# A change to a kernel

A Trainium2 kernel in raw Bass. Each change is traced through the code before it is run; then its result is given, and at the end why.

## The inputs

The reference program's inputs, by name, type and shape:

~~~text
x: float32 [2, 1024, 256]
ctx_1024: float32 [2, 77, 256]
g_xattn: float32 [1]
g_ffn: float32 [1]
L0_xattn_Wq: float32 [256, 256]
L0_xattn_bq: float32 [256]
L0_xattn_Wk: float32 [256, 256]
L0_xattn_bk: float32 [256]
L0_xattn_Wv: float32 [256, 256]
L0_xattn_bv: float32 [256]
L0_ffn_gamma: float32 [256]
L0_ffn_beta: float32 [256]
L0_ffn_router_w: float32 [8, 256]
L0_ffn_W1: float32 [8, 256, 1024]
L0_ffn_W2: float32 [8, 1024, 256]
~~~

## The kernel

This version passes the check below. Parts that the changes do not touch are left out, as marked.

~~~python
from contextlib import ExitStack
import concourse.bass as bass
from concourse import mybir
ALU = mybir.AluOpType
ACT = mybir.ActivationFunctionType
AX = mybir.AxisListType
F32, F16, BF16, I32 = mybir.dt.float32, mybir.dt.float16, mybir.dt.bfloat16, mybir.dt.int32
P = 128
B, S, D = 2, 1024, 256
C = 77
KD = D // P
NT = B * S // P
G = 4
NG = NT // G
E, H = 8, 1024
HC = H // P
TOP = 2
PAIRS = TOP * NT
TILES = (TOP * B * S + E * (P - 1)) // P
# ... lines 20 to 33 stand in the diff
        def sb(name, shape, dt=F32):
            return stack.enter_context(nc.sbuf_tensor(name, shape, dt))
        def sem(name):
            return stack.enter_context(nc.semaphore(name))
        u_rows = nc.dram_tensor("u_rows", [B * S, D], F32, kind="Internal").ap()
        y_rows = nc.dram_tensor("y_rows", [TRASH + 3 * P, D], F32, kind="Internal").ap()
        ps = stack.enter_context(nc.psum_tensor("ps", [P, 8, 512], F32))
        w_hi = sb("w_hi", [P, NW * CHUNK], F16)
        w_lo = sb("w_lo", [P, NW * CHUNK], F16)
        stage = sb("stage", [P, NSTAGE, CHUNK])
        xs = sb("xs", [P, NT, D])
# ... lines 45 to 51 stand in the diff
        pr = view(5120, 2 * G * C).rearrange("p (n i c) -> p n i c", n=2, i=G)
        pT = view(5760, 512)
        late_hi = w_hi[:, (NW - 2) * CHUNK:].bitcast(F32)
        late_lo = w_lo[:, (NW - 2) * CHUNK:].bitcast(F32)
        wq_sb = late_lo[:, 0:512].rearrange("p (k n) -> p k n", k=KD)
        wk_sb = late_lo[:, 512:1024].rearrange("p (k n) -> p k n", k=KD)
# ... lines 58 to 63 stand in the diff
        at_tile = view(0, PAIRS * TILES // 2, BF16).rearrange("p (k t a) -> p k t a", k=TOP, t=NT)
        coded = view(640, PAIRS * 2 * TILES // 2, BF16).rearrange("p (k t c a) -> p k t c a", k=TOP, t=NT, c=2)
        at_lane = view(1920, PAIRS * P // 2, BF16).rearrange("p (n b) -> p n b", n=PAIRS)
        tot = view(3968, E * NT).rearrange("p (e t) -> p e t", e=E)
        cum = view(4096, E * NT).rearrange("p (e t) -> p e t", e=E)
        pos = view(4224, NT * E).rearrange("p (t e) -> p t e", e=E)
        picked = view(4352, PAIRS * E).rearrange("p (k t e) -> p k t e", k=TOP, t=NT)
        ecmp = view(4608, TILES * E)[0:1].rearrange("p (a e) -> p a e", a=TILES)
        slot = view(4920, 3 * PAIRS).rearrange("p (n c) -> p n c", n=3)
        slot_i = view(5016, 3 * PAIRS, I32).rearrange("p (n c) -> p n c", n=3)
        code = view(5112, 2 * TILES).rearrange("p (n c) -> p n c", n=2)
        dstf = view(5190, 2 * TILES).rearrange("p (n c) -> p n c", n=2)
        etab_f = view(5268, TILES)[0:1]
        ug = view(0, 3 * D).rearrange("p (s d) -> p s d", s=3)
        xf = view(768, D).rearrange("p (k t) -> p k t", k=KD)
        xh = view(1024, 3 * D // 2, F16).rearrange("p (s k t) -> p s k t", s=3, k=KD)
        xl = view(1408, 3 * D // 2, F16).rearrange("p (s k t) -> p s k t", s=3, k=KD)
        hs = view(1792, H)
        hh = view(2816, H // 2, F16)
        hl = view(3328, H // 2, F16)
        ys = view(3840, 3 * D).rearrange("p (s d) -> p s d", s=3)
        ident = sb("ident", [P, P])
        before = sb("before", [P, P], BF16)
        ones_b = sb("ones_b", [P, P], BF16)
        ones_f = sb("ones_f", [P, P])
        lane_no = sb("lane_no", [P, P], BF16)
        tile_no = sb("tile_no", [P, TILES])
        choice_lane = sb("choice_lane", [P, TOP])
# ... lines 92 to 113 stand in the diff
        sel = sb("sel", [P, TOP, NT, E])
        sel_sum = sb("sel_sum", [P, NT * E], BF16)
        edge = sb("edge", [P, E + 1])
        ecnt = sb("ecnt", [P, 4, E])
        ecnt_i = sb("ecnt_i", [P, 2, E], I32)
        dst = sb("dst", [P, TILES], I32)
        src = sb("src", [P, TILES], I32)
        etab = sb("etab", [1, TILES], I32)
# ... lines 122 to 141 stand in the diff
        scattered = [sem(f"scattered{s}") for s in range(3)]
        uT_ready, xf_made, xh_made, x_ready = sem("uT_ready"), sem("xf_made"), sem("xh_made"), sem("x_ready")
        h_ready, silu_done, hT_ready = sem("h_ready"), sem("silu_done"), sem("hT_ready")
        hh_made, split_done = sem("hh_made"), sem("split_done")
# ... lines 146 to 153 stand in the diff
        y_view = y_rows[0:TRASH].rearrange("(k p t) d -> k p t d", k=TOP, p=P)
        def group(ap, g):
            return ap[g // 2, :, G * (g % 2):G * (g % 2) + G, :]
        def weight_source(n):
            e = n // 2
            if n % 2 == 0:
                return w1[e].rearrange("(k p) n -> p k n", p=P)
# ... lines 161 to 173 stand in the diff
            ap = flat[:, 1024 * n:1024 * n + 1024] if n < 6 else view(1024 * (n - 6), 1024)
            return ap.rearrange("p (i d) -> p i d", i=G)
        block = stack.enter_context(nc.Block())
        @block.sync
# ... lines 178 to 196 stand in the diff
                if n >= NSTAGE:
                    sp.wait_ge(w_hi_made, n - NSTAGE + 1)
                    sp.wait_ge(w_lo_made, n - NSTAGE + 1)
                shape = "p (k n) -> p k n"
                sp.dma_start(stage[:, n % NSTAGE].rearrange(shape, k=KD if n % 2 == 0 else HC),
                             weight_source(n)).then_inc(w_in[n % NSTAGE], 16)
            for s in range(3):
                sp.wait_ge(scattered[s], 16 * (TILES // 3))
            for g in range(NG):
                for k in range(TOP):
                    sp.dma_start(y_buf(g, k), y_view[k, :, G * g:G * g + G, :]).then_inc(y_in[g], 16)
            for g in range(NG):
                sp.wait_ge(out_made, g + 1)
                sp.dma_start(group(out_view, g), xs[:, G * g:G * g + G, :]).then_inc(out_written, 16)
            sp.wait_ge(out_written, 16 * NG)
        @block.gpsimd
        def _(pool):
            pool.memset(ident[:], 0.0).then_inc(const_chain, 1)
# ... lines 215 to 235 stand in the diff
            pool.affine_select(out=before[:], in_=before[:], compare_op=ALU.is_gt, fill=0.0, base=0,
                               pattern=[[1, P]], channel_multiplier=-1).then_inc(const_made, 1)
            def numbers(ap, pattern, base, channel):
                pool.iota(ap, pattern=pattern, base=base, channel_multiplier=channel,
                          allow_small_or_imprecise_dtypes=True).then_inc(const_made, 1)
            numbers(lane_no[:], [[1, P]], 0, 0)
            numbers(tile_no[:], [[1, TILES]], 0, 0)
            numbers(choice_lane[:], [[P, TOP]], 1, 1)
# ... lines 244 to 254 stand in the diff
                                        in_offset=bass.IndirectOffsetOnAxis(ap=src[:, col:col + 1], axis=0)
                                        ).then_inc(gathered[j % 3], 16)
            for g in range(NG):
                pool.wait_ge(u_written[g], 16)
# ... lines 259 to 269 left out
        def _(act):
            def upper(n):
                act.wait_ge(w_in[n % NSTAGE], 16 * (n // NSTAGE + 1))
                act.activation(w_hi[:, n * CHUNK:(n + 1) * CHUNK], stage[:, n % NSTAGE], ACT.Copy,
                               scale=W_SCALE).then_inc(w_hi_made, 1)
            def copy(to, of):
                act.activation(to, of, ACT.Copy).then_inc(setup_copied, 1)
            def turned_x(g):
# ... lines 278 to 283 stand in the diff
            act.wait_ge(setup_pe, 2)
            copy(wqT, ps[:, 4].rearrange("p (m d) -> p m d", m=KD))
            act.wait_ge(setup_pe, 3)
            act.wait_ge(setup_copied, 1)
            for m in range(KD):
# ... lines 289 to 324 stand in the diff
                for half in range(2):
                    part = slice(512 * half, 512 * half + 512)
                    act.wait_ge(hT_ready, j * 2 + (half + 1))
                    act.activation(hh[:, part], ps[:, 2 + half], ACT.Copy, scale=H_SCALE).then_inc(hh_made, 1)
            def step(j, s, turn):
                if not isinstance(j, int) or j > 0:
                    upper_hidden(j - 1)
                for half in range(2):
                    act.wait_ge(h_ready, j * 2 + (half + 1))
                    act.activation(hs[:, 512 * half:512 * half + 512], ps[:, half], ACT.Silu,
                                   scale=1.0 / (W_SCALE * X_SCALE)).then_inc(silu_done, 1)
                for n in late(j):
                    upper(n)
            tiles_loop(act, step)
            upper_hidden(TILES - 1)
        @block.vector
        def _(dve):
            steps = [0]
            def link(ins):
                steps[0] += 1
                ins.then_inc(dve_step, 1)
                dve.wait_ge(dve_step, steps[0])
            def lower(n):
                dve.wait_ge(w_hi_made, n + 1)
                dve.scalar_tensor_tensor(out=w_lo[:, n * CHUNK:(n + 1) * CHUNK], in0=stage[:, n % NSTAGE],
                                         scalar=W_SCALE, in1=w_hi[:, n * CHUNK:(n + 1) * CHUNK],
                                         op0=ALU.mult, op1=ALU.subtract).then_inc(w_lo_made, 1)
            def moments(g, which):
                for i in range(G):
                    ins = dve.bn_stats(stats[:, i], xs[:, G * g + i])
                link(ins)
                for i in range(G):
                    ins = dve.bn_aggr(mv[:, which, g % 2, i], stats[:, i])
                link(ins)
# ... lines 359 to 372 stand in the diff
                scores = ps[:, 2, 0:G * C].rearrange("p (i c) -> p i c", i=G)
                link(dve.tensor_reduce(small[:, 0], scores, AX.X, ALU.max))
                dve.tensor_tensor(pr[:, g % 2], scores, small[:, 0].unsqueeze(2).to_broadcast([P, G, C]),
                                  ALU.subtract).then_inc(centred, 1)
            def attend(g):
                dve.wait_ge(exped, g + 1)
                link(dve.tensor_reduce(small[:, 1], pr[:, g % 2], AX.X, ALU.add))
                link(dve.reciprocal(small[:, 2], small[:, 1]))
                if g == 0:
                    dve.wait_ge(gates_made, 1)
                link(dve.tensor_scalar(small[:, 3], small[:, 2], tg[:, 0:1], None, ALU.mult))
                dve.wait_ge(attended, g + 1)
                for i in range(G):
                    row = xs[:, G * g + i]
                    ins = dve.scalar_tensor_tensor(out=row, in0=ps[:, 4 + i // 2, D * (i % 2):D * (i % 2) + D],
                                                   scalar=small[:, 3, i:i + 1], in1=row, op0=ALU.mult, op1=ALU.add)
# ... lines 389 to 418 stand in the diff
                link(ins)
                for i in range(G):
                    ins = dve.max_index(top_no[:, G * g + i], top[:, G * g + i], lg[:, i])
                link(ins)
                for k in range(TOP):
                    ins = dve.tensor_tensor(sel[:, k, own], expert_no[:],
                                            top_no[:, own, k:k + 1].to_broadcast([P, G, E]), ALU.is_equal)
                link(ins)
# ... lines 427 to 451 stand in the diff
            link(dve.tensor_copy(tot, ps[:, 7, NT * E:2 * NT * E].rearrange("p (t e) -> p e t", e=E)))
            flat = "p e t -> p (e t)"
            link(dve.tensor_tensor_scan(cum.rearrange(flat), ones_f[:], tot.rearrange(flat), 0.0, ALU.mult, ALU.add))
            link(dve.tensor_copy(edge[:, 1:E + 1], cum[:, :, NT - 1]))
            link(dve.tensor_tensor(ecnt[:, 0], edge[:, 1:E + 1], edge[:, 0:E], ALU.subtract))
            link(dve.tensor_scalar(ecnt_i[:, 0], ecnt[:, 0], float(P - 1), None, ALU.add))
            link(dve.tensor_scalar(ecnt_i[:, 1], ecnt_i[:, 0], 7, None, ALU.arith_shift_right))
            link(dve.tensor_scalar(ecnt[:, 1], ecnt_i[:, 1], 1.0, None, ALU.max))
            link(dve.tensor_tensor_scan(ecnt[:, 2], ones_f[:, 0:E], ecnt[:, 1], 0.0, ALU.mult, ALU.add))
            link(dve.tensor_tensor(ecnt[:, 3], ecnt[:, 2], ecnt[:, 1], ALU.subtract))
            link(dve.scalar_tensor_tensor(out=ecnt[:, 3], in0=ecnt[:, 3], scalar=float(P), in1=edge[:, 0:E],
                                          op0=ALU.mult, op1=ALU.subtract))
            link(dve.tensor_tensor(cum, cum, tot, ALU.subtract))
            link(dve.tensor_tensor(cum, cum, ecnt[:, 3].unsqueeze(2).to_broadcast([P, E, NT]), ALU.add))
            link(dve.tensor_tensor(pos, ps[:, 7, 0:NT * E].rearrange("p (t e) -> p t e", e=E),
                                   cum.rearrange("p e t -> p t e"), ALU.add))
            for k in range(TOP):
                ins = dve.tensor_tensor(picked[:, k], sel[:, k], pos, ALU.mult)
            link(ins)
            link(dve.tensor_reduce(slot[:, 0], picked.rearrange("p k t e -> p (k t) e"), AX.X, ALU.add))
# ... lines 472 to 488 left out
            dve.tensor_tensor(ecmp, tile_no[0:1].unsqueeze(2).to_broadcast([1, TILES, E]),
                              ecnt[0:1, 2].unsqueeze(1).to_broadcast([1, TILES, E]), ALU.is_ge).then_inc(dve_step, 1)
# ... lines 491 to 501 left out
            dve.tensor_scalar(src[:], dst[:], B * S - 1, None, ALU.bitwise_and).then_inc(index_made, 1)
            link(dve.tensor_copy(smx[:, 0], top[:, :, 0]))
            dve.tensor_tensor(top[:], top[:], smx[:, 0].unsqueeze(2).to_broadcast([P, NT, E]), ALU.subtract).then_inc(w_centred, 1)
# ... lines 505 to 511 left out
            def prepare(j, s):
# ... lines 513 to 520 left out
                dve.tensor_tensor(xl[:, s], xf, xh[:, s], ALU.subtract).then_inc(x_ready, 1)
            def evacuate(j, s, turn):
                dve.wait_ge(y_ready, j + 1)
                if not isinstance(turn, int) or turn > 0:
                    dve.wait_ge(scattered[s], turn * 16)
                dve.tensor_copy(ys[:, s], ps[:, 7, 0:D]).then_inc(y_out, 1)
            def lower_hidden(j):
                for half in range(2):
                    part = slice(512 * half, 512 * half + 512)
                    dve.wait_ge(hh_made, j * 2 + (half + 1))
                    dve.scalar_tensor_tensor(out=hl[:, part], in0=ps[:, 2 + half], scalar=H_SCALE, in1=hh[:, part],
                                             op0=ALU.mult, op1=ALU.subtract).then_inc(split_done, 1)
            def step(j, s, turn):
                if not isinstance(j, int) or j > 1:
                    evacuate(j - 2, (s + 1) % 3, turn - (s < 2))
                if not isinstance(j, int) or j > 0:
                    lower_hidden(j - 1)
                prepare(j + 1, (s + 1) % 3)
                for n in late(j):
                    lower(n)
            prepare(0, 0)
            tiles_loop(dve, step)
# ... lines 543 to 548 stand in the diff
                    for i in range(G):
                        row = xs[:, G * g + i]
                        ins = dve.scalar_tensor_tensor(out=row, in0=y_buf(g, k)[:, i], scalar=wts[:, k, G * g + i:G * g + i + 1],
                                                       in1=row, op0=ALU.mult, op1=ALU.add)
                    if k == 0:
                        ins.then_inc(half_done, 1)
                        dve.wait_ge(half_done, g + 1)
# ... lines 556 to 563 stand in the diff
                for b in range(B):
# ... lines 565 to 574 stand in the diff
                    ins = pe.matmul(ps[:, 5, m * B * C:(m + 1) * B * C], wk_sb[:, k, m * P:(m + 1) * P], ctxT[:, k],
                                    start=(k == 0), stop=(k == KD - 1))
# ... lines 577 to 604 stand in the diff
                for i in range(G):
# ... lines 606 to 657 stand in the diff
            for n in range(PAIRS):
                if n % 8 == 0:
                    pe.wait_ge(coded_made, n // 8 + 1)
                ins = pe.matmul(ps[:, 7, 256:256 + 2 * TILES], at_lane[:, n],
                                coded[:, n // NT, n % NT].rearrange("p c a -> p (c a)"),
                                start=(n == 0), stop=(n == PAIRS - 1))
            ins.then_inc(coded_out, 1)
            def turn_rows(j, s, turn):
                pe.wait_ge(gathered[s], (turn + 1) * 16)
                if not isinstance(j, int) or j > 0:
                    pe.wait_ge(x_ready, j)
                for k in range(KD):
                    ins = pe.transpose(ps[:, 6, k * P:(k + 1) * P], ug[:, s, k * P:(k + 1) * P], ident[:])
                ins.then_inc(uT_ready, 1)
            def hidden(j, s, at):
                pe.wait_ge(x_ready, j + 1)
                if j_of(j) is not None:
                    pe.wait_ge(w_lo_made, 2 * min(j_of(j), E - 1) + 2)
# ... lines 676 to 709 left out
            def step(j, s, turn):
                turn_rows(j + 1, (s + 1) % 3, turn + (s == 2))
                if j_of(j) != 0:
                    turn_hidden(j - 1)
                if j_of(j) is None and s == 0:
                    pe.wait_ge(w_lo_made, NW)
                    known["last"] = place(j - 1)
                at = place(j)
                hidden(j, s, at)
                if j_of(j) != 0:
                    back(j - 1, known["last"])
                known["last"] = at
# ... lines 722 to 743 left out
~~~

## The check

Each version is built for the chip and then run in the instruction-level simulator with its race detector on. The run must end, and the outputs must be finite and agree with the reference within bounds. A version can fail by a data race, a semaphore race, a deadlock, NaN or inf, wrong values, a read of memory that it has not written, or a refusal by the build. The simulator fills memory that was never written with NaN and refuses most reads of bytes that still belong to an earlier tile. The race detector takes semaphore waits and drains, with what follows from them, as order. Queue order serves between TensorE's matmuls and transposes, except in the row-tile case below; on another engine it does not order a compute instruction's write after an earlier compute instruction's read, whatever the distance. It also counts as data races, when nothing orders them, two engines on one PSUM bank and 32-partition quadrant, reads included; two matmuls from different row tiles of one tiling mode into one bank and quadrant; and two Pool instructions in which different Q7 cores both read or both write the same 16 partitions, the cores being counted from each operand's start partition. A wait on an engine's compute instruction covers its earlier compute instructions. Most reads of SBUF or PSUM bytes last written under another tensor's name are refused, padding included.

## Change 1, to the kernel above

~~~diff
--- before.py
+++ after.py
@@ -20,14 +20,16 @@
 EPS = 1e-5
 TEMP = 1.5
 BETA = 1.0 / D ** 0.5
-ACT_FILL = [[0, 1], [2, 3], [4, 5], [6], [7, 8], [9]]
-DVE_FILL = [([], [0]), ([1], [2]), ([3], []), ([4], [5]), ([6], []), ([7], [8]), ([9], [])]
+ACT_FILL = [[0, 1], [2], [3, 4], [5, 6], [7, 8]]
+DVE_FILL = [[0], [1], [2, 3], [4, 5], [6, 7, 8]]
 W_SCALE, X_SCALE, H_SCALE = 64.0, 16.0, 16.0
 CHUNK = KD * H
 NW = 2 * E
 NSTAGE = 3
-EARLY = 10
-PEELED = 3
+LATE = [[9, 10], [11], [12], [13], [14], [15]]
+PEELED = len(LATE)
+LOGITS, SPARE = 320, 384
+WARM = 60
 TRASH = TOP * B * S
 def gated_attention_moe(nc, x, ctx, g_x, g_f, wq, bq, wk, bk, wv, bv, gamma, beta, router, w1, w2, out):
     with ExitStack() as stack:
@@ -45,7 +47,6 @@
         arena = sb("arena", [P, 7168])
         def view(start, cols, dt=F32):
             return arena[:, start:start + cols].bitcast(dt) if dt != F32 else arena[:, start:start + cols]
-        xn = view(0, G * D).rearrange("p (i d) -> p i d", i=G)
         xT = view(1024, KD * 512).rearrange("p (k t) -> p k t", k=KD)
         uT = view(2048, KD * 512).rearrange("p (k t) -> p k t", k=KD)
         ub = view(3072, 2 * G * D).rearrange("p (n i d) -> p n i d", n=2, i=G)
@@ -58,6 +59,7 @@
         wv_sb = late_lo[:, 1024:1536].rearrange("p (k n) -> p k n", k=KD)
         wqT = late_lo[:, 1536:2048].rearrange("p (m d) -> p m d", m=KD)
         ctx_sb = late_hi[:, 0:512].rearrange("p (b d) -> p b d", b=B)
+        xn = [ap.rearrange("p (i d) -> p i d", i=G) for ap in (view(0, G * D), late_lo[:, 0:G * D])]
         rows = late_hi[:, 512:768]
         ctxT = late_hi[:, 768:768 + KD * B * C].rearrange("p (k c) -> p k c", k=KD)
         kT = late_hi[:, 1088:1088 + KD * B * C].rearrange("p (k c) -> p k c", k=KD)
@@ -92,22 +94,27 @@
         expert_no = sb("expert_no", [P, G, E])
         ttile_no = sb("ttile_no", [P, NT])
         trash_row = sb("trash_row", [P, TILES])
-        expo = sb("expo", [P, 3 * G])
-        bv_sb = sb("bv_sb", [1, D])
-        g_sb = sb("g_sb", [1, 2])
+        expo = sb("expo", [P, G])
+        vectors = sb("vectors", [P, D + 2 + B * C + E])
+        bv_sb, g_sb = vectors[:, 0:D], vectors[:, D:D + 2]
+        s_bias = vectors[:, D + 2:D + 2 + B * C]
+        r_bias = vectors[:, D + 2 + B * C:]
         tg = sb("tg", [P, 2])
         cols = sb("cols", [P, KD, 12])
         v_sb = sb("v_sb", [P, B * D])
         gk = sb("gk", [P, KD, B * C])
-        s_bias = sb("s_bias", [1, B * C])
         rg = sb("rg", [P, KD, E])
-        r_bias = sb("r_bias", [1, E])
         gb16 = sb("gb16", [P, KD, 2])
         stats = sb("stats", [P, G, 6])
         mv = sb("mv", [P, 2, 2, G, 2])
-        powin = sb("powin", [P, 3, 3 * G])
-        powout = sb("powout", [P, 3, 3 * G])
-        small = sb("small", [P, 5, G])
+        var1 = sb("var1", [P, 2, G])
+        rstd1 = sb("rstd1", [P, 2, G])
+        var2 = sb("var2", [P, 2, NG, G])
+        rstd2 = sb("rstd2", [P, 2, NG, G])
+        less_mean = sb("less_mean", [P, NG, G])
+        u_bias = sb("u_bias", [P, NG, G])
+        res_scale = sb("res_scale", [P, 3, NG, G])
+        small = sb("small", [P, 4, G])
         lg = sb("lg", [P, G, E])
         top = sb("top", [P, NT, E])
         top_no = sb("top_no", [P, NT, E], mybir.dt.uint32)
@@ -122,20 +129,23 @@
         smx = sb("smx", [P, 2, NT])
         wts = sb("wts", [P, TOP, NT])
         x_in = [sem(f"x_in{g}") for g in range(NG)]
-        small_in, w_in = sem("small_in"), [sem(f"w_in{n}") for n in range(NSTAGE)]
+        rows_in, wq_in, wk_in, wv_in, vectors_in = (sem(n) for n in ("rows_in", "wq_in", "wk_in", "wv_in", "vectors_in"))
+        w_in = [sem(f"w_in{n}") for n in range(NSTAGE)]
         const_made, const_chain = sem("const_made"), sem("const_chain")
         w_hi_made, w_lo_made = sem("w_hi_made"), sem("w_lo_made")
-        setup_pe, setup_copied, gates_in = sem("setup_pe"), sem("setup_copied"), sem("gates_in")
+        setup_pe, setup_copied, vectors_made = sem("setup_pe"), sem("setup_copied"), sem("vectors_made")
         ident_made, gates_made = sem("ident_made"), sem("gates_made")
         stats1, pow1, xn_made = sem("stats1"), sem("pow1"), sem("xn_made")
         x_turned, xT_made = sem("x_turned"), sem("xT_made")
         scored, centred, exped = sem("scored"), sem("centred"), sem("exped")
         p_turned, pT_made, attended = sem("p_turned"), sem("pT_made"), sem("attended")
-        summed, x2_made, stats2, pow2, u_made, res_made = (sem(n) for n in ("summed", "x2_made", "stats2", "pow2", "u_made", "res_made"))
+        x2_made, stats2, pow_chain, pow2, pow3, u_made = (sem(n) for n in ("x2_made", "stats2", "pow_chain", "pow2", "pow3", "u_made"))
+        warm_made, res_coded = sem("warm_made"), sem("res_coded")
         u_written = [sem(f"u_written{g}") for g in range(NG)]
         u_turned, uT_made = sem("u_turned"), sem("uT_made")
         logits_done, logits_read, ranked = sem("logits_done"), sem("logits_read"), sem("ranked")
         counted, coded_made, coded_out, index_made = (sem(n) for n in ("counted", "coded_made", "coded_out", "index_made"))
+        res_made = sem("res_made")
         w_centred, w_exped = sem("w_centred"), sem("w_exped")
         dve_step = sem("dve_step")
         gathered = [sem(f"gathered{s}") for s in range(3)]
@@ -146,8 +156,8 @@
         y_ready, y_out = sem("y_ready"), sem("y_out")
         y_in = [sem(f"y_in{g}") for g in range(NG)]
         half_done, out_made, out_written = sem("half_done"), sem("out_made"), sem("out_written")
-        N_SMALL = 10
-        N_CONST = 12
+        N_ROWS, N_VECTORS = 6, 3
+        N_CONST = 11
         x_view = x.rearrange("b (p i) d -> b p i d", p=P)
         out_view = out.rearrange("b (p i) d -> b p i d", p=P)
         u_view = u_rows.rearrange("(p t) d -> p t d", p=P)
@@ -161,13 +171,12 @@
             return w2[e].rearrange("(c p) n -> p c n", p=P)
         def tiles_loop(eng, step):
             for j in range(PEELED):
-                step(j, j, 0)
+                step(j, j % 3, j // 3)
             with eng.Fori(0, (TILES - PEELED) // 3) as i:
                 for t in range(3):
-                    step(i * 3 + (3 + t), t, i + 1)
+                    step(i * 3 + (PEELED + t), t, i + PEELED // 3)
         def late(j):
-            first = EARLY + 2 * j
-            return range(first, min(first + 2, NW)) if isinstance(j, int) else range(0)
+            return LATE[j] if isinstance(j, int) else []
         def y_buf(g, k):
             n = 2 * g + k
             flat = stage[:].rearrange("p s n -> p (s n)")
@@ -178,19 +187,10 @@
         def _(sp):
             def load_x(g):
                 sp.dma_start(xs[:, G * g:G * g + G, :], group(x_view, g)).then_inc(x_in[g], 16)
-            def load_small(dst_, src_):
-                sp.dma_start(dst_, src_).then_inc(small_in, 16)
             load_x(0)
-            load_small(ctx_sb[0:C], ctx.rearrange("b c d -> c b d"))
-            load_small(rows[0:1], bq.unsqueeze(0))
-            load_small(rows[1:2], bk.unsqueeze(0))
-            load_small(rows[2:3], gamma.unsqueeze(0))
-            load_small(rows[3:4], beta.unsqueeze(0))
-            load_small(rows[4:12], router)
+            for w_sb, w, landed in ((wk_sb, wk, wk_in), (wq_sb, wq, wq_in), (wv_sb, wv, wv_in)):
+                sp.dma_start(w_sb, w.rearrange("(k p) n -> p k n", p=P)).then_inc(landed, 16)
             load_x(1)
-            for w_sb, w in ((wq_sb, wq), (wk_sb, wk), (wv_sb, wv)):
-                load_small(w_sb, w.rearrange("(k p) n -> p k n", p=P))
-            load_small(bv_sb[:], bv.unsqueeze(0))
             for g in range(2, NG):
                 load_x(g)
             for n in range(NW):
@@ -215,21 +215,26 @@
             pool.wait_ge(const_chain, 1)
             pool.affine_select(out=ident[:], in_=ident[:], compare_op=ALU.not_equal, fill=1.0, base=0,
                                pattern=[[-1, P]], channel_multiplier=1).then_inc(ident_made, 1)
-            pool.memset(expo[:, 0:2 * G], -0.5).then_inc(const_made, 1)
-            pool.memset(expo[:, 2 * G:3 * G], 0.5).then_inc(const_made, 1)
-            pool.wait_ge(const_made, 2)
+            pool.memset(vectors[:], 0.0).then_inc(vectors_made, 1)
+            pool.memset(ones_b[:], 1.0).then_inc(warm_made, 1)
+            pool.wait_ge(vectors_made, 1)
+            pool.dma_start(bv_sb[0:1], bv.unsqueeze(0)).then_inc(vectors_in, 16)
+            pool.dma_start(g_sb[0:1, 0:1], g_x.unsqueeze(0)).then_inc(vectors_in, 16)
+            pool.dma_start(g_sb[0:1, 1:2], g_f.unsqueeze(0)).then_inc(vectors_in, 16)
+            pool.memset(expo[:], -0.5).then_inc(const_made, 1)
+            pool.memset(ones_f[:], 1.0).then_inc(const_made, 1)
+            pool.wait_ge(const_made, 1)
             def power_x(g):
                 pool.wait_ge(stats1, g + 1)
-                pool.tensor_tensor(powout[:, g % 2, 0:G], powin[:, g % 2, 0:G], expo[:, 0:G], ALU.pow).then_inc(pow1, 1)
+                pool.tensor_tensor(rstd1[:, g % 2], var1[:, g % 2], expo[:], ALU.pow).then_inc(pow1, 1)
             def power_x2(g):
                 pool.wait_ge(stats2, g + 1)
-                pool.tensor_tensor(powout[:, 2], powin[:, 2], expo[:], ALU.pow).then_inc(pow2, 1)
+                pool.tensor_tensor(rstd2[:, 0, g], var2[:, 0, g], expo[:], ALU.pow).then_inc(pow_chain, 1)
+                pool.wait_ge(pow_chain, g + 1)
+                pool.tensor_tensor(u_bias[:, g], less_mean[:, g], rstd2[:, 0, g], ALU.mult).then_inc(pow2, 1)
+                pool.tensor_tensor(rstd2[:, 1, g], var2[:, 1, g], expo[:], ALU.pow).then_inc(pow3, 1)
             power_x(0)
-            pool.memset(ones_f[:], 1.0).then_inc(const_made, 1)
-            pool.dma_start(g_sb[:, 0:1], g_x.unsqueeze(0)).then_inc(gates_in, 16)
-            pool.dma_start(g_sb[:, 1:2], g_f.unsqueeze(0)).then_inc(gates_in, 16)
             power_x(1)
-            pool.memset(ones_b[:], 1.0).then_inc(const_made, 1)
             pool.memset(edge[:, 0:1], 0.0).then_inc(const_made, 1)
             pool.memset(before[:], 1.0).then_inc(const_chain, 1)
             pool.wait_ge(const_chain, 2)
@@ -244,11 +249,10 @@
             numbers(ttile_no[:], [[1, NT]], 0, 0)
             numbers(expert_no[:], [[0, G], [1, E]], 0, 0)
             numbers(trash_row[:].rearrange("p (n r) -> p n r", r=3), [[0, TILES // 3], [P, 3]], TRASH + NT, 1)
-            power_x(2)
-            for t in range(2, NG + 2):
-                power_x2(t - 2)
-                if t + 1 < NG:
-                    power_x(t + 1)
+            for t in range(NG):
+                if t + 2 < NG:
+                    power_x(t + 2)
+                power_x2(t)
             def gather(j):
                 col = min(j, TILES - 1)
                 pool.indirect_dma_start(out=ug[:, j % 3], out_offset=None, in_=u_rows,
@@ -278,6 +282,14 @@
                 act.wait_ge(x_turned, g + 1)
                 for k in range(KD):
                     act.activation(xT[:, k], ps[:, k], ACT.Copy).then_inc(xT_made, 1)
+            def load_rows(to, of):
+                act.dma_start(to, of).then_inc(rows_in, 16)
+            load_rows(ctx_sb[0:C], ctx.rearrange("b c d -> c b d"))
+            load_rows(rows[0:1], bq.unsqueeze(0))
+            load_rows(rows[1:2], bk.unsqueeze(0))
+            load_rows(rows[2:3], gamma.unsqueeze(0))
+            load_rows(rows[3:4], beta.unsqueeze(0))
+            load_rows(rows[4:12], router)
             act.wait_ge(setup_pe, 1)
             copy(cols[:].rearrange("p k n -> p (k n)"), ps[:, 7, 0:24])
             copy(ctxT, ps[:, 6, 0:KD * B * C].rearrange("p (k c) -> p k c", k=KD))
@@ -289,36 +301,52 @@
                 act.activation(kT[:, m], ps[:, 5, m * B * C:(m + 1) * B * C], ACT.Identity,
                                bias=cols[:, m, 1:2]).then_inc(setup_copied, 1)
             turned_x(0)
+            act.wait_ge(setup_pe, 4)
+            copy(gk[:], ps[:, 4, 0:KD * B * C].rearrange("p (k c) -> p k c", k=KD))
+            act.wait_ge(vectors_made, 1)
+            copy(s_bias[0:1], ps[0:1, 7, 32:32 + B * C])
+            copy(r_bias[0:1], ps[0:1, 7, 200:208])
             for k in range(KD):
                 act.activation(rg[:, k], cols[:, k, 4:12], ACT.Copy, scale=cols[:, k, 2:3]).then_inc(setup_copied, 1)
             act.activation(gb16[:], cols[:, :, 2:4], ACT.Copy, scale=X_SCALE).then_inc(setup_copied, 1)
-            act.wait_ge(setup_pe, 4)
-            copy(gk[:], ps[:, 4, 0:KD * B * C].rearrange("p (k c) -> p k c", k=KD))
             act.wait_ge(setup_pe, 5)
-            copy(s_bias[:], ps[0:1, 7, 32:32 + B * C])
-            copy(r_bias[:], ps[0:1, 7, 200:208])
             copy(v_sb[0:C], ps[0:C, 3])
             act.activation(tg[:], ps[:, 7, 210:212], ACT.Tanh).then_inc(gates_made, 1)
-            for n in ACT_FILL[0]:
-                upper(n)
-            for t in range(1, NG + 2):
-                if 1 <= t <= NG:
-                    g = t - 1
-                    act.wait_ge(centred, g + 1)
-                    act.activation(pr[:, g % 2], pr[:, g % 2], ACT.Exp, scale=BETA).then_inc(exped, 1)
-                    act.wait_ge(p_turned, g + 1)
-                    act.activation(pT[0:C], ps[0:C, 3], ACT.Copy).then_inc(pT_made, 1)
-                if t >= 2:
-                    g = t - 2
-                    act.wait_ge(u_made, g + 1)
-                    act.dma_start(u_view[:, G * g:G * g + G, :], ub[:, g % 2]).then_inc(u_written[g], 16)
-                    act.wait_ge(u_turned, g + 1)
-                    for k in range(KD):
-                        act.activation(uT[:, k], ps[:, k], ACT.Copy).then_inc(uT_made, 1)
-                if t < NG:
-                    turned_x(t)
+            def norm_u(g):
+                act.wait_ge(pow2, g + 1)
+                if g >= 2:
+                    act.wait_ge(u_written[g - 2], 16)
+                for i in range(G):
+                    ins = act.activation(ub[:, g % 2, i], xs[:, G * g + i], ACT.Identity, bias=u_bias[:, g, i:i + 1],
+                                         scale=rstd2[:, 0, g, i:i + 1])
+                ins.then_inc(u_made, 1)
+            def turned_u(g):
+                act.wait_ge(u_made, g + 1)
+                act.dma_start(u_view[:, G * g:G * g + G, :], ub[:, g % 2]).then_inc(u_written[g], 16)
+                act.wait_ge(u_turned, g + 1)
+                for k in range(KD):
+                    act.activation(uT[:, k], ps[:, 6 + k], ACT.Copy).then_inc(uT_made, 1)
+            for t in range(NG):
                 for n in ACT_FILL[t]:
                     upper(n)
+                if t >= 1:
+                    norm_u(t - 1)
+                act.wait_ge(centred, t + 1)
+                act.activation(pr[:, t % 2], pr[:, t % 2], ACT.Exp, scale=BETA).then_inc(exped, 1)
+                if t >= 1:
+                    turned_u(t - 1)
+                act.wait_ge(p_turned, t + 1)
+                act.activation(pT[0:C], ps[0:C, 3], ACT.Copy).then_inc(pT_made, 1)
+                if t + 1 < NG:
+                    turned_x(t + 1)
+            for n in ACT_FILL[NG]:
+                upper(n)
+            norm_u(NG - 1)
+            turned_u(NG - 1)
+            act.wait_ge(res_coded, 1)
+            for t in range(NT):
+                act.activation(xs[:, t], xs[:, t], ACT.Identity, bias=res_scale[:, 2, t // G, t % G:t % G + 1],
+                               scale=res_scale[:, 1, t // G, t % G:t % G + 1]).then_inc(res_made, 1)
             act.wait_ge(w_centred, 1)
             act.activation(top[:], top[:], ACT.Exp, scale=1.0 / TEMP).then_inc(w_exped, 1)
             def upper_hidden(j):
@@ -359,14 +387,16 @@
             def variance_x(g):
                 dve.wait_ge(x_in[g], 16)
                 moments(g, 0)
-                dve.tensor_scalar(powin[:, g % 2, 0:G], mv[:, 0, g % 2, :, 1], EPS, None, ALU.add).then_inc(stats1, 1)
+                dve.tensor_scalar(var1[:, g % 2], mv[:, 0, g % 2, :, 1], EPS, None, ALU.add).then_inc(stats1, 1)
             def norm_x(g):
-                if g >= 1:
-                    dve.wait_ge(x_turned, g)
+                if g == 1:
+                    dve.wait_ge(setup_pe, 3)
+                if g >= 2:
+                    dve.wait_ge(x_turned, g - 1)
                 dve.wait_ge(pow1, g + 1)
                 for i in range(G):
-                    ins = dve.tensor_scalar(xn[:, i], xs[:, G * g + i], mv[:, 0, g % 2, i, 0:1],
-                                            powout[:, g % 2, i:i + 1], ALU.subtract, ALU.mult)
+                    ins = dve.tensor_scalar(xn[g % 2][:, i], xs[:, G * g + i], mv[:, 0, g % 2, i, 0:1],
+                                            rstd1[:, g % 2, i:i + 1], ALU.subtract, ALU.mult)
                 ins.then_inc(xn_made, 1)
             def centre(g):
                 dve.wait_ge(scored, g + 1)
@@ -389,30 +419,14 @@
                 ins.then_inc(x2_made, 1)
                 dve.wait_ge(x2_made, g + 1)
                 moments(g, 1)
-                var = mv[:, 1, g % 2, :, 1]
-                dve.tensor_scalar(powin[:, 2, 0:G], var, EPS, None, ALU.add)
-                for n in (1, 2):
-                    ins = dve.tensor_scalar(powin[:, 2, n * G:(n + 1) * G], var, 1.0 + EPS, EPS * EPS, ALU.mult, ALU.add)
-                ins.then_inc(stats2, 1)
-            def norm_x2(g):
-                dve.wait_ge(pow2, g + 1)
-                if g >= 2:
-                    dve.wait_ge(u_written[g - 2], 16)
-                for i in range(G):
-                    ins = dve.tensor_scalar(ub[:, g % 2, i], xs[:, G * g + i], mv[:, 1, g % 2, i, 0:1],
-                                            powout[:, 2, G + i:G + i + 1], ALU.subtract, ALU.mult)
-                ins.then_inc(u_made, 1)
-                link(dve.scalar_tensor_tensor(out=small[:, 4], in0=powout[:, 2, 0:G], scalar=tg[:, 1:2],
-                                              in1=powout[:, 2, 2 * G:3 * G], op0=ALU.mult, op1=ALU.mult))
-                for i in range(G):
-                    row = xs[:, G * g + i]
-                    ins = dve.scalar_tensor_tensor(out=row, in0=ub[:, g % 2, i], scalar=small[:, 4, i:i + 1], in1=row,
-                                                   op0=ALU.mult, op1=ALU.add)
-                link(ins)
+                mean, var = mv[:, 1, g % 2, :, 0], mv[:, 1, g % 2, :, 1]
+                dve.tensor_scalar(var2[:, 0, g], var, 1.0 + EPS, EPS * EPS, ALU.mult, ALU.add)
+                dve.tensor_scalar(less_mean[:, g], mean, -1.0, None, ALU.mult)
+                dve.tensor_scalar(var2[:, 1, g], var, EPS, None, ALU.add).then_inc(stats2, 1)
             def choose(g):
                 own = slice(G * g, G * g + G)
                 dve.wait_ge(logits_done, g + 1)
-                dve.tensor_copy(lg[:], ps[:, 6, 0:G * E].rearrange("p (i e) -> p i e", i=G)).then_inc(logits_read, 1)
+                dve.tensor_copy(lg[:], ps[:, 2, LOGITS:LOGITS + G * E].rearrange("p (i e) -> p i e", i=G)).then_inc(logits_read, 1)
                 dve.wait_ge(logits_read, g + 1)
                 for i in range(G):
                     ins = dve.max(top[:, G * g + i], lg[:, i])
@@ -427,25 +441,29 @@
                 dve.tensor_tensor(sel_sum[:, G * E * g:G * E * (g + 1)].rearrange("p (i e) -> p i e", i=G),
                                   sel[:, 0, own], sel[:, 1, own], ALU.add).then_inc(ranked, 1)
             variance_x(0)
-            for t in range(NG + 3):
-                if 2 <= t < NG + 2:
-                    attend(t - 2)
-                if t + 1 < NG:
-                    variance_x(t + 1)
-                if 1 <= t <= NG:
-                    centre(t - 1)
-                for n in DVE_FILL[t][0]:
+            variance_x(1)
+            norm_x(0)
+            norm_x(1)
+            for t in range(NG):
+                centre(t)
+                if t + 2 < NG:
+                    variance_x(t + 2)
+                for n in DVE_FILL[t]:
                     lower(n)
-                if 2 <= t < NG + 2:
-                    norm_x2(t - 2)
-                if t < NG:
-                    norm_x(t)
-                for n in DVE_FILL[t][1]:
-                    lower(n)
-                if t == 3:
+                if t + 2 < NG:
+                    norm_x(t + 2)
+                attend(t)
+                if t == 1:
                     dve.wait_ge(const_made, N_CONST)
-                if t >= 3:
-                    choose(t - 3)
+                if t >= 1:
+                    choose(t - 1)
+            dve.wait_ge(pow3, NG)
+            link(dve.tensor_scalar(res_scale[:, 0], rstd2[:, 1], tg[:, 1:2], None, ALU.mult))
+            dve.tensor_scalar(res_scale[:, 1], res_scale[:, 0], 1.0, None, ALU.add)
+            dve.tensor_tensor(res_scale[:, 2], res_scale[:, 0], less_mean[:], ALU.mult).then_inc(res_coded, 1)
+            for n in DVE_FILL[NG]:
+                lower(n)
+            choose(NG - 1)
             for g in (NG - 2, NG - 1):
                 dve.wait_ge(u_written[g], 16)
             dve.wait_ge(counted, 1)
@@ -543,6 +561,7 @@
             evacuate(TILES - 2, (TILES - 2) % 3, (TILES - 2) // 3)
             lower_hidden(TILES - 1)
             evacuate(TILES - 1, (TILES - 1) % 3, (TILES - 1) // 3)
+            dve.wait_ge(res_made, NT)
             for g in range(NG):
                 dve.wait_ge(y_in[g], 16 * TOP)
                 for k in range(TOP):
@@ -556,8 +575,13 @@
                 ins.then_inc(out_made, 1)
         @block.tensor
         def _(pe):
+            def keep_warm(times):
+                for _ in range(times):
+                    pe.matmul(ps[:, 2, SPARE:SPARE + P], ones_b[:], ones_b[:], start=True, stop=True)
+            pe.wait_ge(warm_made, 1)
+            keep_warm(WARM)
             pe.wait_ge(ident_made, 1)
-            pe.wait_ge(small_in, 16 * N_SMALL)
+            pe.wait_ge(rows_in, 16 * N_ROWS)
             for k in range(KD):
                 pe.transpose(ps[:, 7, 12 * k:12 * k + 12], rows[0:12, k * P:(k + 1) * P], ident[0:12, 0:12])
             for k in range(KD):
@@ -565,10 +589,12 @@
                     n = (k * B + b) * C
                     ins = pe.transpose(ps[:, 6, n:n + C], ctx_sb[0:C, b, k * P:(k + 1) * P], ident[0:C, 0:C])
             ins.then_inc(setup_pe, 1)
+            pe.wait_ge(wq_in, 16)
             for m in range(KD):
                 for k in range(KD):
                     ins = pe.transpose(ps[:, 4, (m * KD + k) * P:(m * KD + k + 1) * P], wq_sb[:, k, m * P:(m + 1) * P], ident[:])
             ins.then_inc(setup_pe, 1)
+            pe.wait_ge(wk_in, 16)
             pe.wait_ge(setup_copied, 2)
             for m in range(KD):
                 for k in range(KD):
@@ -577,28 +603,28 @@
             ins.then_inc(setup_pe, 1)
             def turn_x(g):
                 pe.wait_ge(xn_made, g + 1)
-                if g >= 2:
-                    pe.wait_ge(uT_made, KD * (g - 1))
                 for i in range(G):
                     for k in range(KD):
-                        ins = pe.transpose(ps[:, k, i * P:(i + 1) * P], xn[:, i, k * P:(k + 1) * P], ident[:])
+                        ins = pe.transpose(ps[:, k, i * P:(i + 1) * P], xn[g % 2][:, i, k * P:(k + 1) * P], ident[:])
                 ins.then_inc(x_turned, 1)
             def score(g):
-                pe.wait_ge(xT_made, KD * (g + 1))
                 if g >= 1:
                     pe.wait_ge(centred, g)
-                for i in range(G):
-                    o = ps[:, 2, i * C:(i + 1) * C]
-                    b = g // 2
+                b = g // 2
+                pe.matmul(ps[:, 2, 0:G * C].rearrange("p (i c) -> p i c", i=G), ones_f[:],
+                          s_bias[:, b * C:(b + 1) * C].unsqueeze(1).to_broadcast([P, G, C]), start=True, stop=False)
+                pe.wait_ge(xT_made, KD * (g + 1))
+                for i in range(G):
                     for k in range(KD):
-                        pe.matmul(o, xT[:, k, i * P:(i + 1) * P], gk[:, k, b * C:(b + 1) * C], start=(k == 0), stop=False)
-                    ins = pe.matmul(o, ones_f[0:1, :], s_bias[:, b * C:(b + 1) * C], start=False, stop=True)
+                        ins = pe.matmul(ps[:, 2, i * C:(i + 1) * C], xT[:, k, i * P:(i + 1) * P],
+                                        gk[:, k, b * C:(b + 1) * C], start=False, stop=(i == G - 1 and k == KD - 1))
                 ins.then_inc(scored, 1)
-            def attend(g):
+            def turn_p(g):
                 pe.wait_ge(exped, g + 1)
                 for i in range(G):
                     ins = pe.transpose(ps[0:C, 3, i * P:(i + 1) * P], pr[:, g % 2, i], ident[:])
                 ins.then_inc(p_turned, 1)
+            def attend(g):
                 pe.wait_ge(pT_made, g + 1)
                 if g >= 1:
                     pe.wait_ge(x2_made, g)
@@ -606,52 +632,60 @@
                     ins = pe.matmul(ps[:, 4 + i // 2, D * (i % 2):D * (i % 2) + D], pT[0:C, i * P:(i + 1) * P],
                                     v_sb[0:C, (g // 2) * D:(g // 2 + 1) * D], start=True, stop=True)
                 ins.then_inc(attended, 1)
+            def turn_u(g):
+                pe.wait_ge(u_made, g + 1)
+                for k in range(KD):
+                    for i in range(G):
+                        ins = pe.transpose(ps[:, 6 + k, i * P:(i + 1) * P], ub[:, g % 2, i, k * P:(k + 1) * P], ident[:])
+                ins.then_inc(u_turned, 1)
             def route(g):
-                pe.wait_ge(u_made, g + 1)
-                pe.wait_ge(xT_made, KD * min(g + 2, NG))
-                for i in range(G):
-                    for k in range(KD):
-                        ins = pe.transpose(ps[:, k, i * P:(i + 1) * P], ub[:, g % 2, i, k * P:(k + 1) * P], ident[:])
-                ins.then_inc(u_turned, 1)
-                pe.wait_ge(uT_made, KD * (g + 1))
                 if g >= 1:
                     pe.wait_ge(logits_read, g)
-                for i in range(G):
-                    o = ps[:, 6, i * E:(i + 1) * E]
+                o = ps[:, 2, LOGITS:LOGITS + G * E]
+                pe.matmul(o.rearrange("p (i e) -> p i e", i=G), ones_f[:], r_bias.unsqueeze(1).to_broadcast([P, G, E]),
+                          start=True, stop=False)
+                pe.wait_ge(uT_made, KD * (g + 1))
+                for i in range(G):
                     for k in range(KD):
-                        pe.matmul(o, uT[:, k, i * P:(i + 1) * P], rg[:, k], start=(k == 0), stop=False)
-                    ins = pe.matmul(o, ones_f[0:1, :], r_bias[:], start=False, stop=True)
+                        ins = pe.matmul(o[:, i * E:(i + 1) * E], uT[:, k, i * P:(i + 1) * P], rg[:, k],
+                                        start=False, stop=(i == G - 1 and k == KD - 1))
                 ins.then_inc(logits_done, 1)
             turn_x(0)
             pe.wait_ge(setup_copied, 5)
             for k in range(KD):
                 for m in range(KD):
-                    ins = pe.matmul(ps[:, 4, k * B * C:(k + 1) * B * C], wqT[:, m, k * P:(k + 1) * P], kT[:, m],
-                                    start=(m == 0), stop=(m == KD - 1))
-            ins.then_inc(setup_pe, 1)
-            pe.wait_ge(const_made, 3)
+                    pe.matmul(ps[:, 4, k * B * C:(k + 1) * B * C], wqT[:, m, k * P:(k + 1) * P], kT[:, m],
+                              start=(m == 0), stop=(m == KD - 1))
             for m in range(KD):
                 pe.matmul(ps[0:1, 7, 32:32 + B * C], cols[:, m, 0:1], kT[:, m], start=(m == 0), stop=(m == KD - 1))
             for k in range(KD):
-                pe.matmul(ps[0:1, 7, 200:208], cols[:, k, 3:4], cols[:, k, 4:12], start=(k == 0), stop=(k == KD - 1))
+                ins = pe.matmul(ps[0:1, 7, 200:208], cols[:, k, 3:4], cols[:, k, 4:12], start=(k == 0), stop=(k == KD - 1))
+            ins.then_inc(setup_pe, 1)
+            pe.wait_ge(const_made, 2)
+            pe.wait_ge(setup_copied, 7)
+            score(0)
+            pe.wait_ge(wv_in, 16)
+            pe.wait_ge(vectors_in, 16 * N_VECTORS)
             for b in range(B):
                 for k in range(KD):
                     pe.matmul(ps[0:C, 3, b * D:(b + 1) * D], ctxT[:, k, b * C:(b + 1) * C], wv_sb[:, k],
                               start=(k == 0), stop=False)
-                pe.matmul(ps[0:C, 3, b * D:(b + 1) * D], ones_f[0:1, 0:C], bv_sb[:], start=False, stop=True)
-            pe.wait_ge(gates_in, 32)
-            pe.matmul(ps[:, 7, 210:212], ones_f[0:1, :], g_sb[:], start=True, stop=True).then_inc(setup_pe, 1)
+                pe.matmul(ps[0:C, 3, b * D:(b + 1) * D], ones_f[:, 0:C], bv_sb, start=False, stop=True)
+            pe.matmul(ps[:, 7, 210:212], ones_f[:], g_sb, start=True, stop=True).then_inc(setup_pe, 1)
             pe.wait_ge(setup_copied, 12)
-            score(0)
-            for t in range(1, NG + 2):
-                if t <= NG:
-                    attend(t - 1)
-                if t >= 2:
-                    route(t - 2)
-                if t < NG:
-                    turn_x(t)
-                    score(t)
             pe.wait_ge(gates_made, 1)
+            for t in range(NG):
+                if t >= 1:
+                    turn_u(t - 1)
+                turn_p(t)
+                attend(t)
+                if t >= 1:
+                    route(t - 1)
+                if t + 1 < NG:
+                    turn_x(t + 1)
+                    score(t + 1)
+            turn_u(NG - 1)
+            route(NG - 1)
             pe.wait_ge(ranked, NG)
             pe.matmul(ps[:, 7, 0:NT * E], before[:], sel_sum[:], start=True, stop=True)
             pe.matmul(ps[:, 7, NT * E:2 * NT * E], ones_b[:], sel_sum[:], start=True, stop=True).then_inc(counted, 1)
~~~

### Trace

1. Hunks in order.
- Constants: fill lists, `LATE`, `PEELED = 6`, `LOGITS, SPARE = 320, 384`, `WARM = 60`.
- Views: `xn` becomes two buffers, the second on `late_lo[:, 0:1024]`.
- Tensors: `expo` shrinks, `vectors` holds bv, gates and biases; `var1`, `rstd1`, `var2`, `rstd2`, `less_mean`, `u_bias` and `res_scale` are new.
- Semaphores: `small_in` is split; `warm_made`, `vectors_made`, `pow_chain`, `pow3` and `res_coded` are new; `N_CONST` goes 12 to 11.
- `tiles_loop` and `late` are reindexed.
- SP, ACT and Pool divide the setup loads.
- Pool: memsets are reordered, and `power_x2` becomes three instructions.
- ACT: copies are reordered; `norm_u`, `turned_u` and the residual scaling are added.
- DVE: new group loop, `res_scale`, and logits read from bank 2.
- DVE tail: a wait on `res_made`.
- PE: warm-up in bank 2, full-height bias matmuls, u transposes in banks 6 and 7, new order.

2. Loop indices. Does peeling six tiles keep slots and turns consistent? TILES = (4096 + 1016)//128 = 39. Peeled j = 0..5 give s = 0,1,2,0,1,2 and turn 0,0,0,1,1,1. The loop has (39-6)/3 = 11 trips; i=0 gives j=6,7,8 with turn 2, i=5 gives j=21,22,23 with turn 7, and i=10 gives j=36,37,38 with turn 12. These agree. For the weights, `ACT_FILL` covers 0..8 and `LATE` covers 9..15, so all 16 chunks are named once.

3. Second `xn`. It overlays wq_sb and wk_sb. `if g == 1: dve.wait_ge(setup_pe, 3)` puts its write after the transposes of wq and the matmuls reading wk. For g=2, `x_turned >= 1` frees buffer 0; for g=3, `x_turned >= 2` frees buffer 1. Can `lower(14)` overwrite it early? Chunk 14 is in LATE[4], long after turn_x(3). That reuse is ordered.

4. Full-height bias matmuls. Who writes rows 1..127 of `vectors`? `pool.memset(vectors[:], 0.0)` does, and the three DMAs wait on `vectors_made`. ACT waits on it before copying s_bias and r_bias into row 0. For the gates and bv, PE waits for `vectors_in` 48. The zeros are covered.

5. Setup counts on ACT. cols and ctxT give setup_copied 2, wqT 3, kT 5, gk 6, s_bias 7, r_bias 8, rg 10, gb16 11, v_sb 12. PE waits 2, 5, 7 and 12, all reachable.

6. Is wait 7 enough for bank 7? ACT's `copy(r_bias[0:1], ps[0:1, 7, 200:208])` is increment 8. PE passes 7, runs score(0) and the v matmuls, then writes `ps[:, 7, 210:212]`. score(0) waits on `xT_made`, which ACT raises before that copy; `wv_in` and `vectors_in` are DMA counts. No printed wait orders the r_bias read before the gate matmul. Both touch bank 7, quadrant 0. The Trainium skill's PSUM page asks for ordering by bank and quadrant, not by address, so this pair is an unordered bank conflict, though the gate matmul is normally many instructions later.

7. Bank 2 groups. A score group closes before route's `start=True`, and route closes before the next score, so bit clearing destroys no partial sum. Is the DVE logits read protected from score? At t=1 PE runs route(0), turn_x(2), score(2). score(2) waits for centred 2, already raised by centre(1), and issues its bias matmul before waiting on xT_made. DVE's choose(0) comes later and reads `ps[:, 2, 320:352]`. PE first waits on `logits_read` in route(1). turn_x(2) needs xn_made 3, raised by norm_x(2) at t=0. So score(2) and choose(0) are unordered on bank 2: a second conflict, provided DVE gets there.

8. Does DVE reach choose(0)? At t=1 it executes `dve.wait_ge(const_made, N_CONST)` with N_CONST = 11. The old increments were: two expo memsets (2), ones_f (3), ones_b (4), edge (5), before's affine_select (6), lane_no, tile_no, choice_lane, ttile_no, expert_no and trash_row (12). That matches the old constant exactly, so the old wait needed no unseen increment.

9. The new increments are: expo (1), ones_f (2), edge (3), before's affine_select (4), then six calls of `numbers` (10). ones_b now increments `warm_made`, and the vectors memset increments `vectors_made`. One expo memset is gone. Two increments were removed, yet the constant fell by one.

10. Could an eleventh come from elsewhere? The numbered gaps around this code are filled by the diff, and `numbers` is called three times in the unchanged lines and three times in the context. The unshown Pool lines follow `pool.wait_ge(u_written[g], 16)` for every g. u_written[3] needs u_made 4, pow2 4 and stats2 4, so attend(3) on DVE, which stands behind this wait. Even a hidden increment there would come too late. const_made stays at 10.

11. What stops with it? DVE has done attend(1), so stats2 = 2. Pool finishes power_x2(1) and waits for stats2 3. PE reaches score(2), then needs centred 3 through exped 3 for turn_p(2). ACT waits for centred 3. Nothing raises const_made.

12. Other waits. `pow3` reaches 4 with `wait_ge(pow3, NG)`; res_made reaches 16 = NT; rows_in is 96. turn_u's use of bank 7 starts after gates_made, and the counting matmuls come after ranked 4, which follows the last uT copies. No further shortage appears.

13. Weighing. The bank 7 pair of step 6 depends on an adverse schedule unless reported from ordering alone, and it lies earlier in time. The bank 2 pair of step 7 needs a DVE read that the stuck wait blocks. The wait for 11 against 10 increments fails on every schedule. The forecast is a hang at DVE's const_made wait, with a reported bank race as the main alternative.

Verdict before the run: it deadlocks (chance of passing: 2 in 100).

### Result

The version failed with a data race.

~~~text
PsumBankConflict: PSUM bank conflict (core 0): PE WRITE(ps) and the earlier Activation READ(ps) both use PSUM bank 7, partitions 0-31, and nothing orders them: the earlier instruction is Activation instruction #16 and engine PE is only synchronized with Activation instructions through #15.
Prior Instruction I-517 : ACT Activation out=[dt.float32@vectors_set+412:[[420, 1], [1, 8]]] in=[dt.float32@ps_set+3784:[[4096, 1], [1, 8]], 0, 1, 0] func=ActivationFunctionType.Copy  update:S[setup_copied]++1
Current Instruction I-1500 :  PE Matmult out=[dt.float32@ps_set+3794:[[4096, 128], [1, 2]]] in=[dt.float32@vectors_set+256:[[420, 128], [1, 2]], dt.float32@ones_f_set:[[128, 128], [1, 128]]] start_tensor_calc=True stop_tensor_calc=True tile_size=(128, 128) tile_position=(0, 0)  update:S[setup_pe]++1
~~~

## Trying a fix

Step 6 found this: Activation #16, `setup_copied` 8, reads bank 7; the gate matmul, I-1500, knows ACT only through #15, count 7. The PE wait becomes 8. Step 7's bank 2 pair and step 9's count of 10 against `N_CONST = 11` are also mended.

~~~diff
--- before.py
+++ after.py
@@ -158,5 +158,5 @@
         half_done, out_made, out_written = sem("half_done"), sem("out_made"), sem("out_written")
         N_ROWS, N_VECTORS = 6, 3
-        N_CONST = 11
+        N_CONST = 10
         x_view = x.rearrange("b (p i) d -> b p i d", p=P)
         out_view = out.rearrange("b (p i) d -> b p i d", p=P)
@@ -609,4 +609,6 @@
                 ins.then_inc(x_turned, 1)
             def score(g):
+                if g >= 2:
+                    pe.wait_ge(logits_read, g - 1)
                 if g >= 1:
                     pe.wait_ge(centred, g)
@@ -663,5 +665,5 @@
             ins.then_inc(setup_pe, 1)
             pe.wait_ge(const_made, 2)
-            pe.wait_ge(setup_copied, 7)
+            pe.wait_ge(setup_copied, 8)
             score(0)
             pe.wait_ge(wv_in, 16)
~~~

Count 8 covers the `r_bias` read before any later bank 7 write, and needs nothing from `score(0)`. In `score(g)` the wait for `logits_read` g - 1 is met by `choose(g - 2)`, whose logits come from the preceding `route(g - 2)`, so no cycle forms. Ten `const_made` increments meet the new constant. The residual risk is another fault that the early stop hid, such as numerics of the broadcast bias matmuls or a bank pair in left-out lines. Chance of passing: 85 in 100.

The patched version passed the check.

The run confirms that the three edits together pass; no run took one alone, so the hunks for `logits_read` and `N_CONST` are not proven singly, and the patched version was not run on a chip. The patch cures the named pair and keeps the change. It gives up `score(0)` overlapping the r_bias copy. A wait for 8 directly before the gate matmul would order the pair and leave `score(0)` at count 7.

## Why change 1 failed

The rule that decides is the check's: two engines on one PSUM bank and 32-partition quadrant need an order, reads included. The Trainium skill's "PSUM — Partial Sum Buffer" states it for the chip: such accesses at once raise an error, even at different addresses. Whether they would overlap there is not run.

Before the change ACT copied both biases after `act.wait_ge(setup_pe, 5)`, the gate matmul's own increment.

The trace in hindsight. Step 6 found the exact pair and the right counts. Step 13 went wrong in ranking it: it "depends on an adverse schedule unless reported from ordering alone". The check takes semaphore waits and drains, with what follows from them, as order, and none joined this pair. Its race detector needs no real overlap, so the 15 matmuls between the wait for 7 and the gate matmul do not help. The gate matmul also stands in setup, before PE's group loop, and needs nothing from DVE's const_made wait at t=1, so that wait could not stop the run ahead of it.

The shortage in steps 8 to 11 holds on recount: 1 expo, 1 ones_f, 1 edge, 1 before and 6 `numbers` make 10 against 11. The hang itself was not run, because the run stopped at the bank 7 pair.

The bank 2 pair in step 7 also holds on recount and was not reported by a run. The patched version orders it with the wait on `logits_read` in `score(g)`.

To carry over. When a change moves a PSUM read ahead of the wait that covered it, recount the semaphore for the next access, read or write, by another engine to the same bank and quadrant. Under this check an unordered pair met in setup outranks a certain hang that comes later.
